# A change to a kernel

A Trainium2 kernel in raw Bass. Each change is traced through the code before it is run; then its result is given, and at the end why.

## The inputs

The reference program's inputs, by name, type and shape:

~~~text
x: float32 [8, 128, 256]
ctx_512: float32 [8, 128, 64]
L0_attn_in_proj_w: float32 [1024, 256]
L0_attn_conv_w: float32 [512, 4]
L0_attn_x_proj_w: float32 [160, 512]
L0_attn_dt_proj_w: float32 [512, 128]
L0_attn_dt_proj_b: float32 [512]
L0_attn_A_log: float32 [512, 16]
L0_attn_D: float32 [512]
L0_attn_out_proj_w: float32 [256, 512]
L0_xattn_Wq: float32 [2048, 256]
L0_xattn_w_kc_q: float32 [16, 128, 192]
L0_xattn_w_kc_kv: float32 [16, 128, 64]
L0_xattn_W_qr: float32 [16, 192, 64]
L0_xattn_W_kr: float32 [16, 64, 64]
L0_xattn_Wo: float32 [256, 2048]
L0_ffn_w_up: float32 [512, 256]
L0_ffn_w_down: float32 [256, 512]
~~~

## The kernel

This version passes the check below. Parts that the changes do not touch are left out, as marked.

~~~python
from contextlib import ExitStack
import numpy as np
import concourse.bass as bass
from concourse import mybir
F32 = mybir.dt.float32
BF16 = mybir.dt.bfloat16
ALU = mybir.AluOpType
ACT = mybir.ActivationFunctionType
AX = mybir.AxisListType
P = 128
T = 8
DM = 256
DI = 512
NST = 16
CONV = 4
RANK = 128
NH = 16
DQ = 192
HQ = DQ // 2
DC = 64
FF = 512
TOK = T * P
KM = DM // P
CI = DI // P
SA = 2
AG = NST // SA
# ... lines 27 to 33 stand in the diff
LN_EPS = 1e-5
Q_EPS = 1e-5
# ... lines 36 to 38 left out
LOG1P = ((-1.0091787944050354, 1.054368620450876), (0.085037870813565, 1.8093737199472424),
         (1.4305584042100898, 1.6479691307745081), (2.329466771417105, 0.6592544967069442))
def need(eng, sem, count):
    if isinstance(count, int) and count <= 0:
        return
# ... lines 44 to 50 stand in the diff
        def sem(name):
            return stack.enter_context(nc.semaphore(name))
        ps = stack.enter_context(nc.psum_tensor("ps", [P, 8, 512], F32))
        Mw = sb("Mw", [P, KM, 2, NH * HQ])
        Nw = sb("Nw", [P, G, 2, 4, P])
# ... lines 56 to 69 stand in the diff
        yT = sb("yT", [P, CI, P])
        x_t = sb("x_t", [P, DM])
        zs_t = sb("zs_t", [P, DI])
        ud_t = sb("ud_t", [P, DI])
        x1 = sb("x1", [P, DM])
# ... lines 75 to 81 stand in the diff
        fsum, wsc, rws = small[:, 0:2], small[:, 2:4], small[:, 4:6]
        neghalf = small[:, 6:7]
# ... lines 84 to 87 left out
        rsum = small[:, 36:40]
        qmax, qinv, deq = small[:, 40:41], small[:, 41:42], small[:, 43:44]
# ... lines 90 to 121 stand in the diff
        dA = reg_b[:, 8192:12288].rearrange("p (b n d) -> p b n d", b=RING, n=SA)
        delta_r = reg_c[:, 0:4096].rearrange("p (t d) -> p t d", t=T)
        du_r = reg_c[:, 4096:8192].rearrange("p (t d) -> p t d", t=T)
# ... lines 125 to 146 left out
        hT = carve(512).rearrange("p (k n) -> p k n", k=FF // P)
        x3 = carve(256)
# ... lines 149 to 168 stand in the diff
        st_x = sem("st_x"); st_z = sem("st_z"); st_u = sem("st_u")
        y2_s = sem("y2_s")
        op_s = sem("op_s"); ln1 = sem("ln1"); rs1 = sem("rs1"); x1_s = sem("x1_s")
        x1Tm = sem("x1Tm"); x1Te = sem("x1Te"); x1_out = sem("x1_out")
        ld_rope = sem("ld_rope"); ld_had = sem("ld_had")
# ... lines 174 to 180 left out
        t9m = sem("t9m"); t9e = sem("t9e"); t10m = sem("t10m"); q2c = sem("q2c"); q2_s = sem("q2_s")
        t11m = sem("t11m"); t11e = sem("t11e"); xr_s = sem("xr_s")
        t12m = sem("t12m"); ln3 = sem("ln3"); rs3 = sem("rs3")
        x3_s = sem("x3_s"); out_s = sem("out_s"); deq_s = sem("deq_s")
# ... lines 185 to 197 stand in the diff
        for kind, c in jobs:
            who = "act" if kind in by_act else "dve"
            tally[who] += 1
            freed[(kind, c)] = (who, tally[who])
        def pair(job):
# ... lines 203 to 212 stand in the diff
        @block.sync
# ... lines 214 to 259 stand in the diff
                need(sp, y2_s, t)
                sp.dma_start(zs_t[:, :], zs_dram[t]).then_inc(st_z, 16)
                need(sp, op_s, t)
                sp.dma_start(x_t[:, :].rearrange("p (k n) -> p k n", k=KM), x_tiles[t]).then_inc(st_x, 16)
# ... lines 264 to 274 stand in the diff
            sp.dma_start(had_s, had).then_inc(ld_had, 16)
            store_x1(T - 1)
# ... lines 277 to 292 left out
        def _(pe):
            def mm(o, l, r, start=True, stop=True):
                return pe.matmul(o, l, r, start=start, stop=stop)
            waited = set()
            def once(s, n):
                if (s.name, n) not in waited:
                    waited.add((s.name, n))
                    pe.wait_ge(s, n)
            for j, job in enumerate(jobs):
                kind, c = job
# ... lines 303 to 306 left out
                of = flat(job)
# ... lines 308 to 328 left out
                elif kind == "BCT":
                    pe.wait_ge(dve_free, freed[("BC", 0)][1])
                    once(ld["consts"], 16)
# ... lines 332 to 392 stand in the diff
                                 skip_group_check=True)
# ... lines 394 to 399 left out
            def state_sum(slot, count, last_state):
                pe.wait_ge(hc_s, count)
                for c in range(CI):
                    last = turn_onto(Y[:, c * P:(c + 1) * P], hc[:, slot, c * P:(c + 1) * P], False, last_state)
                last.then_inc(y_s, 1)
# ... lines 405 to 410 stand in the diff
                for k in range(KM):
                    last = turn_onto(ps[:, 6, k * P:(k + 1) * P], x_t[:, k * P:(k + 1) * P], False, True)
                last.then_inc(op_s, 1)
# ... lines 414 to 433 stand in the diff
                    pe.wait_ge(x1Te, t + 1)
                need(pe, ropem, k)
                for ab in range(2):
                    for c in range(QC):
                        col = (QC * g + c) * P
# ... lines 439 to 576 left out
        @block.scalar
# ... lines 578 to 589 stand in the diff
                take(("Z", p))
# ... lines 591 to 621 stand in the diff
                act.activation(ps[:, n % RING, :], dA[:, n // SA % RING, n % SA, :], ACT.Exp,
                               scale=-1.0).then_inc(da_s, 1)
# ... lines 624 to 676 stand in the diff
                    if n >= BEHIND:
# ... lines 678 to 687 stand in the diff
            def take_q(k, g):
                act.wait_ge(qmm, k + 1)
                need(act, smm, k - 1)
                act.activation(qk[:, g % 2].rearrange("p i n -> p (i n)"), ps[:, 2, 0:256], ACT.Copy).then_inc(qev, 1)
            def soft(k, g):
                act.wait_ge(mx, k + 1)
                need(act, ptm, k - 1)
                for h in range(HG):
                    last = act.activation(prob[:, g % 2, h, :], scores_of[:, h % 2, h // 2, :], ACT.Exp,
                                          bias=negm[:, g % 2, h:h + 1], accum_out=sums[:, g % 2, h:h + 1])
# ... lines 698 to 758 left out
        def _(pool):
            for i, (a, _) in enumerate(LOG1P):
                pool.memset(shift[:, i:i + 1], -a)
            pool.memset(neghalf, -0.5).then_inc(cst, 1)
# ... lines 763 to 769 stand in the diff
            hd = DC // 2
            cos = rkv_s[:, 0:1, :].to_broadcast([P, T, DC])
            pool.tensor_tensor(kv_rows[:, :, :], ctx_s, cos, ALU.mult).then_inc(kvp, 1)
# ... lines 773 to 775 left out
            pool.tensor_tensor(v[:, :, hd:DC], ctx_s[:, :, 0:hd],
                               rkv_s[:, 1:2, hd:DC].to_broadcast([P, T, hd]), ALU.mult).then_inc(kvp, 1)
            pool.wait_ge(kvp, 3)
            pool.tensor_tensor(kv_rows[:, :, :], kv_rows[:, :, :], v, ALU.add).then_inc(kvp, 1)
# ... lines 780 to 802 stand in the diff
                                   Abc[:, g * SA:(g + 1) * SA, :], ALU.mult).then_inc(arg_s, 1)
# ... lines 804 to 812 stand in the diff
            with pool.Fori(2, T) as t:
# ... lines 814 to 821 left out
            def keep_x2(t):
                pool.wait_ge(x2_s, t + 1)
                need(pool, ln3, 4 * t - 3)
                pool.sem_inc(pool_passed, 1)
                pool.tensor_copy(x2, x2_new).then_inc(xr_s, 1)
            def step_kv(t):
                need(pool, cxm, G * t)
# ... lines 829 to 834 stand in the diff
            def slots(t, proj, merge, ff):
# ... lines 836 to 855 left out
        def _(dve):
            def take(job):
                dve.wait_ge(pe_job, pos[job] + 1)
# ... lines 859 to 876 left out
            dve.tensor_reduce(fsum[:, 1:2], wdn_raw, AX.X, ALU.add, apply_absolute_value=True).then_inc(ffs, 1)
            take(("FF", 0))
            dve.tensor_scalar(wsc, flat(("FF", 0))[:, 0:2], 1.0 / (FF * DM), Q_EPS, ALU.mult,
                              ALU.max).then_inc(dve_free, 1)
# ... lines 881 to 941 stand in the diff
                return bc[:, bass.ds(t, 1), n:n + 1].rearrange("p t n -> p (t n)")
            def state_decay(t, n):
                dve.wait_ge(da_s, NST * (t - 1) + n + 1)
# ... lines 945 to 978 left out
            def scan_step(t):
                state_decay(t, 0)
                for n in range(NST):
                    if n < NST - 1:
                        state_decay(t, n + 1)
                    state_add(t, n)
                    if n == 3:
                        gate(t - 1)
                    elif n == 9:
                        norm1_stats(t - 1)
                    elif n == 11:
                        norm1(t - 1)
# ... lines 991 to 1102 left out
    return (np.repeat(np.sin(f), 2, axis=-1).astype(np.float32),
            np.repeat(np.cos(f), 2, axis=-1).astype(np.float32))
# ... lines 1105 to 1112 left out
def _constants():
# ... lines 1114 to 1116 left out
    rope_q = np.stack([np.stack([pick(cos[:, :HQ]), pick(cos[:, HQ:])], 1),
# ... lines 1118 to 1120 left out
    return {
        "ident_c": np.eye(P, dtype=np.float32),
# ... lines 1123 to 1128 stand in the diff
    from concourse.bass_utils import run_bass_kernel_spmd
# ... lines 1130 to 1133 left out
    cols = lambda v: c(v.reshape(CI, P).T)
    arrays = {
        "x_fm": _tiles(x.reshape(TOK, DM).T),
        "x_tiles": c(x.transpose(0, 2, 1).reshape(T, KM, P, P).transpose(0, 2, 1, 3)),
        "wx": _tiles(w_in[:DI].T),
        "wz": _tiles(w_in[DI:].T),
# ... lines 1140 to 1146 stand in the diff
        "w_q": _tiles(a["L0_xattn_Wq"]),
        "w_kcq": c(a["L0_xattn_w_kc_q"].transpose(1, 0, 2)),
# ... lines 1149 to 1151 left out
        "w_o": _tiles(a["L0_xattn_Wo"].T),
        "ctx_kv": c(a["ctx_512"].transpose(1, 0, 2)),
        "w_up": c(_tiles(a["L0_ffn_w_up"].T).reshape(P, -1)),
        "w_dn": c(_tiles(a["L0_ffn_w_down"].T).reshape(P, -1)),
        **_constants(),
    }
    nc = bacc.Bacc("TRN2", target_bir_lowering=False, num_devices=1)
    args = [nc.dram_tensor(n, v.shape, F32, kind="ExternalInput").ap() for n, v in arrays.items()]
# ... lines 1160 to 1165 stand in the diff
~~~

## The check

Each version is built for the chip and then run in the instruction-level simulator with its race detector on. The run must end, and the outputs must be finite and agree with the reference within bounds. A version can fail by a data race, a semaphore race, a deadlock, NaN or inf, wrong values, a read of memory that it has not written, or a refusal by the build. The simulator fills memory that was never written with NaN and refuses most reads of bytes that still belong to an earlier tile.

## Change 1, to the kernel above

~~~diff
--- before.py
+++ after.py
@@ -27,7 +27,10 @@
 NA = 4
 RING = 4
 WRING = 4
+MRING = 2 * (DM + DQ)
 BEHIND = 3
+PE_SIDE = (0, 4, 8, 10)
+ACT_SIDE = (5, 9, 13, 15)
 G = 4
 HG = NH // G
 QC = HG * HQ // P
@@ -44,7 +47,7 @@
     eng.wait_ge(sem, count)
 def decoder_layer(nc, x_fm, x_tiles, wx, wz, conv_w, w_xp, w_dt, b_dt, a_log, d_skip, w_out,
                   w_q, w_kcq, w_qr, w_kr, w_kckv, w_o, ctx_kv, w_up, w_dn,
-                  ident_c, rope_q, rope_kv, had, out, zs_dram, ud_dram, x1_dram):
+                  ident_c, rope_q, rope_kv, had, zeros, out, zs_dram, ud_dram, x1_dram, a_dram):
     with ExitStack() as stack:
         def sb(name, shape, dt=F32):
             return stack.enter_context(nc.sbuf_tensor(name, shape, dt))
@@ -56,14 +59,13 @@
         Pw = sb("Pw", [P, NH // 2, DM])
         ident = sb("ident", [P, P])
         identb = sb("identb", [P, P], BF16)
-        ones = sb("ones", [P, P])
         wupq = sb("wupq", [P, KM, FF], BF16)
         wdnq = sb("wdnq", [P, FF // P, DM], BF16)
         kvT = sb("kvT", [P, T, P])
         kv_rows = sb("kv_rows", [P, T, DC])
         x1T = sb("x1T", [P, KM, TOK])
         w_out_s = sb("w_out_s", [P, CI, DM])
-        reg_a = sb("reg_a", [P, 9216])
+        reg_a = sb("reg_a", [P, 8192])
         reg_b = sb("reg_b", [P, 12288])
         reg_c = sb("reg_c", [P, 8192])
         hc = sb("hc", [P, WRING, DI])
@@ -75,7 +77,7 @@
         bc = sb("bc", [P, T, 2 * NST])
         cb_n = sb("cb_n", [P, NST])
         convw_s = sb("convw_s", [P, CI, CONV])
-        bdt_s = sb("bdt_s", [P, CI])
+        mring = sb("mring", [P, 2, MRING])
         dsk_s = sb("dsk_s", [P, CI])
         rkv_s = sb("rkv_s", [P, 2, DC])
         small = sb("small", [P, 64])
@@ -90,32 +92,34 @@
         qmax2, qinv2, deq2 = small[:, 44:45], small[:, 45:46], small[:, 47:48]
         stats2, aggr2 = small[:, 48:54], small[:, 54:56]
         cb0 = small[:, 62:63]
+        spare = small[:, 63:64]
         veps2, rstd2 = small[:, 56:57], small[:, 57:58]
         shift = small[:, 58:62]
-        wq_s = reg_a[:, 0:4096].rearrange("p (h m) -> p h m", h=NH)
-        kcq_s = reg_a[:, 4096:7168].rearrange("p (h q) -> p h q", h=NH)
-        wqr_s = reg_a[:, 0:3072]
-        wkr_s = reg_a[:, 3072:4096]
-        wo_s = reg_a[:, 4096:8192].rearrange("p (h m) -> p h m", h=NH)
-        kckv_s = reg_a[:, 8192:9216]
+        mw_flat = Mw[:, :, :, :].rearrange("p k a n -> p (k a n)")
+        nw_flat = Nw[:, :, :, :, :].rearrange("p g a c n -> p (g a c n)")
+        pw_flat = Pw[:, :, :].rearrange("p a m -> p (a m)")
+        wo_s = mw_flat[:, 0:4096].rearrange("p (h m) -> p h m", h=NH)
+        kckv_s = mw_flat[:, 4096:5120]
+        wqr_s = mw_flat[0:DC, 0:3072]
+        wkr_s = mw_flat[0:DC, 3072:4096]
+        kvdup = mw_flat[:, 5120:6144].rearrange("p (t n) -> p t n", t=T)
         U = reg_b[:, 0:4096].rearrange("p (c n) -> p c n", c=CI)
-        E = reg_b[:, 4096:8192].rearrange("p (c n) -> p c n", c=CI)
-        RX = reg_b[:, 8192:12288].rearrange("p (c n) -> p c n", c=CI)
-        xT = reg_c[:, 0:2048].rearrange("p (k n) -> p k n", k=KM)
-        wx_s = reg_c[:, 2048:3072].rearrange("p (k n) -> p k n", k=KM)
-        wz_s = reg_c[:, 3072:4096].rearrange("p (k n) -> p k n", k=KM)
-        dtr = reg_c[:, 4096:5120]
-        wxp_s = reg_c[:, 5120:5760].rearrange("p (c n) -> p c n", c=CI)
-        zs_st = reg_c[:, 6144:8192].rearrange("p (b n) -> p b n", b=2)
+        E = reg_b[:, 4096:6144].rearrange("p (s n) -> p s n", s=2)
+        ud_st = reg_b[:, 8192:10240].rearrange("p (s n) -> p s n", s=2)
+        squares = [reg_b[:, o:o + 1024] for o in (6144, 7168, 10240, 11264)]
+        xT = nw_flat[:, 0:2048].rearrange("p (k n) -> p k n", k=KM)
+        wx_s = nw_flat[:, 2048:3072].rearrange("p (k n) -> p k n", k=KM)
+        wz_s = nw_flat[:, 3072:4096].rearrange("p (k n) -> p k n", k=KM)
+        dtr = pw_flat[:, 0:1024]
+        wxp_s = pw_flat[:, 1024:1664].rearrange("p (c n) -> p c n", c=CI)
+        zs_st = x1T[:, :, :]
+        bdt_bc = mring[:, 0:1, 0:DI]
+        ones = x1[:, 0:P]
+        a_c = x1[:, P:P + NST * DI // P]
         wdt_s = zs_t[:, :]
         bcT = x_t[:, :]
         diag_d = ud_t[:, :].rearrange("p (c n) -> p c n", c=CI)
-        squares = [x1T[:, 0, :], x1T[:, 1, :]] + [
-            Pw[:, 4 * i:4 * i + 4, :].rearrange("p a m -> p (a m)") for i in range(2)]
-        ud_st = Nw[:, :, :, :, :].rearrange("p g a c n -> p (g a c n)").rearrange(
-            "p (c t n) -> p c t n", c=CI, t=T)
         wup_raw, wdn_raw = kvT[:, :, :].rearrange("p t n -> p (t n)"), hc[:, 2:4, :].rearrange("p s d -> p (s d)")
-        kvdup = hc[:, 0:2, :].rearrange("p s d -> p (s d)").rearrange("p (t n) -> p t n", t=T)
         ctx_s = yT[:, :, :].rearrange("p c n -> p (c n)").rearrange("p (t d) -> p t d", t=T)
         Abc = reg_a[:, 0:NST * DI].rearrange("p (n d) -> p n d", n=NST)
         H = reg_b[:, 0:NST * DI].rearrange("p (n d) -> p n d", n=NST)
@@ -149,20 +153,20 @@
         xh = carve(256)
         qb16 = carve(256).bitcast(BF16)
         qT16 = carve(256).bitcast(BF16).rearrange("p (k n) -> p k n", k=FF // P)
-        names = ("xT xT2 wx wz small1 xp a1 a2 a3 ffw ctx consts wout abc0 abc1 abc2 abc3").split()
+        names = ("xT xT2 wx wz convw dsk bdt alog xp wqr wo ffw ctx consts wout zero abc0 abc1 abc2 abc3 m0 m1").split()
         ld = {n: sem("ld_" + n) for n in names}
         pe_job = sem("pe_job")
         act_free = sem("act_free")
         dve_free = sem("dve_free")
         tap3 = sem("tap3"); conv_s = sem("conv_s"); silu_s = sem("silu_s")
-        abs_s = sem("abs_s"); exp_s = sem("exp_s")
+        abs_s = sem("abs_s"); exp_s = sem("exp_s"); ae_s = sem("ae_s"); a_out = sem("a_out")
         soft_s = sem("soft_s"); sqr_s = sem("sqr_s")
-        delta_s = sem("delta_s"); du_s = sem("du_s"); diagd_s = sem("diagd_s")
-        z_out = [sem(f"z_out{i}") for i in range(2)]; ud_out = sem("ud_out")
+        delta_s = sem("delta_s"); diagd_s = sem("diagd_s")
+        z_out = [sem(f"z_out{i}") for i in range(2)]; ud_out = [sem(f"ud_out{i}") for i in range(2)]
+        side_m = sem("side_m"); side_e = sem("side_e")
         kvp = sem("kvp"); kv_ready = sem("kv_ready")
-        nzero = sem("nzero"); wzero = sem("wzero"); cst = sem("cst")
+        cst = sem("cst")
         ffs = sem("ffs"); ffq = sem("ffq")
-        abc_s = sem("abc_s")
         dve_passed = sem("dve_passed"); pool_passed = sem("pool_passed"); act_passed = sem("act_passed")
         arg_s = sem("arg_s"); da_s = sem("da_s"); dah_s = sem("dah_s"); h_s = sem("h_s")
         cb_s = sem("cb_s"); hc_s = sem("hc_s"); y_s = sem("y_s"); udm = sem("udm")
@@ -185,13 +189,13 @@
         lev_s = sem("lev_s"); lev2_s = sem("lev2_s"); xh_s = sem("xh_s")
         def row(kind, *cs):
             return [(kind, c) for c in cs]
-        def turns(*cs):
-            return [(kind, c) for c in cs for kind in ("TDELTA", "TDU")]
-        jobs = row("X", *range(CI)) + row("Z", 0, 1) + row("FF", 0) + row("DTR", 0)
-        jobs += row("DT", *range(CI)) + row("BC", 0) + row("UD", *range(CI)) + row("BCT", 0) + row("M", 0, 1, 2, 3)
-        jobs += row("Z", 2, 3) + row("M", 4, 5, 6, 7)
-        jobs += row("KV", 0) + turns(0) + row("N", *range(QC)) + turns(1, 2, 3) + row("P", 0, 1)
-        by_act = ("Z", "DTR", "N", "P", "TDELTA", "TDU", "UD")
+        jobs = row("X", *range(CI)) + row("Z", 0) + row("DTR", 0) + row("FF", 0) + row("DT", 0, 1) + row("BC", 0)
+        jobs += row("DT", 2) + row("BCT", 0) + row("DT", 3) + row("UD", 0, 1, 2) + row("Z", 1, 2, 3) + row("UD", 3)
+        jobs += row("TU", *range(T // 2))
+        by_act = ("Z", "DTR", "UD")
+        side = row("KV", 0, 1) + row("P", *range(4)) + row("N", *range(2 * QC)) + row("M", *range(NH))
+        side_pos = {job: j for j, job in enumerate(side)}
+        per_step = len(side) // (T - 1)
         pos = {job: j for j, job in enumerate(jobs)}
         freed = {}
         tally = {"act": 0, "dve": 0}
@@ -203,10 +207,8 @@
             return ps[:, 2 * (pos[job] % 4):2 * (pos[job] % 4) + 2, :]
         def flat(job):
             return pair(job).rearrange("p a n -> p (a n)")
-        def query_products(p, i):
-            h = 2 * p + i
-            return (Mw[:, :, :, h * HQ:(h + 1) * HQ],
-                    pair(("M", p))[:, i, 0:2 * DQ].rearrange("p (k a j) -> p k a j", k=KM, a=2))
+        def side_bank(job):
+            return ps[:, 5 + 2 * (side_pos[job] % 2), :]
         scores_of = ps[:, 3:6:2, 0:256].rearrange("p e (i n) -> p e i n", i=2)
         context_of = ps[:, 7, 256:512]
         block = stack.enter_context(nc.Block())
@@ -214,46 +216,60 @@
         def _(sp):
             sp.dma_start(wx_s, wx).then_inc(ld["wx"], 16)
             sp.dma_start(xT[:, :, 0:512], x_fm[:, :, 0:512]).then_inc(ld["xT"], 16)
+            sp.dma_start(a_c, a_log.rearrange("n d -> (n d)").rearrange("(p j) -> p j", p=P)).then_inc(ld["alog"], 16)
             sp.dma_start(xT[:, :, 512:TOK], x_fm[:, :, 512:TOK]).then_inc(ld["xT2"], 16)
-            sp.dma_start(convw_s[:, :, :], conv_w).then_inc(ld["small1"], 16)
-            sp.dma_start(bdt_s[:, :], b_dt).then_inc(ld["small1"], 16)
-            sp.dma_start(dsk_s[:, :], d_skip).then_inc(ld["small1"], 16)
+            sp.dma_start(convw_s[:, :, :], conv_w).then_inc(ld["convw"], 16)
             sp.dma_start(wz_s, wz).then_inc(ld["wz"], 16)
             sp.dma_start(ident[:, :], ident_c).then_inc(ld["consts"], 16)
+            sp.dma_start(dsk_s[:, :], d_skip).then_inc(ld["dsk"], 16)
             sp.dma_start(wxp_s, w_xp).then_inc(ld["xp"], 16)
             sp.dma_start(wdt_s, w_dt).then_inc(ld["xp"], 16)
+            sp.dma_start(wup_raw, w_up).then_inc(ld["ffw"], 16)
+            sp.dma_start(wdn_raw, w_dn).then_inc(ld["ffw"], 16)
+            sp.wait_ge(ae_s, 1)
+            sp.dma_start(a_dram.rearrange("n d -> (n d)").rearrange("(p j) -> p j", p=P), a_c).then_inc(a_out, 16)
+            sp.dma_start(bdt_bc, b_dt.partition_broadcast(P)).then_inc(ld["bdt"], 16)
             sp.dma_start(ctx_s, ctx_kv).then_inc(ld["ctx"], 16)
             sp.dma_start(rkv_s[:, :, :], rope_kv).then_inc(ld["ctx"], 16)
-            sp.dma_start(wup_raw, w_up).then_inc(ld["ffw"], 16)
-            sp.dma_start(wdn_raw, w_dn).then_inc(ld["ffw"], 16)
-            sp.dma_start(wq_s, w_q).then_inc(ld["a1"], 16)
-            sp.dma_start(kcq_s, w_kcq).then_inc(ld["a1"], 16)
+            sp.wait_ge(a_out, 16)
+            for g in range(NST // NA):
+                sp.dma_start(Abc[:, g * NA:(g + 1) * NA, :],
+                             a_dram[g * NA:(g + 1) * NA].rearrange("n d -> (n d)").partition_broadcast(P)
+                             ).then_inc(ld[f"abc{g}"], 16)
             sp.dma_start(w_out_s[:, :, :], w_out).then_inc(ld["wout"], 16)
+            sp.dma_start(wo_s, w_o).then_inc(ld["wo"], 16)
+            sp.dma_start(kckv_s, w_kckv).then_inc(ld["wo"], 16)
             def store_gates(p):
                 sp.wait_ge(act_free, freed[("Z", p)][1])
                 sp.dma_start(zs_dram[:, :, p * P:(p + 1) * P].rearrange("t d b -> d t b"),
                              zs_st[:, p % 2, :].rearrange("p (t b) -> p t b", t=T)).then_inc(z_out[p % 2], 16)
+            def store_skip(p):
+                sp.wait_ge(act_free, freed[("UD", p)][1])
+                sp.dma_start(ud_dram[2 * p:2 * p + 2].rearrange("t b d -> b t d"),
+                             ud_st[:, p % 2, :].rearrange("p (t d) -> p t d", t=2)).then_inc(ud_out[p % 2], 16)
+            def load_m(m):
+                s = m % 2
+                if m == 0:
+                    sp.wait_ge(dve_free, freed[("DT", T // 2 - 1)][1])
+                if m >= 2:
+                    sp.wait_ge(side_m, side_pos[("M", 2 * m - 3)] + 1)
+                sp.dma_start(mring[:, s, 0:2 * DM], w_q[:, 2 * m:2 * m + 2, :]).then_inc(ld[f"m{s}"], 16)
+                sp.dma_start(mring[:, s, 2 * DM:MRING], w_kcq[:, 2 * m:2 * m + 2, :]).then_inc(ld[f"m{s}"], 16)
             store_gates(0)
-            store_gates(1)
-            for c in range(CI):
-                sp.wait_ge(act_free, freed[("UD", c)][1])
-                sp.dma_start(ud_dram[:, :, c * P:(c + 1) * P].rearrange("t b d -> b t d"),
-                             ud_st[:, c]).then_inc(ud_out, 16)
-            store_gates(2)
-            store_gates(3)
-            sp.wait_ge(pe_job, pos[("M", NH // 2 - 1)] + 1)
-            sp.dma_start(wqr_s[0:DC], w_qr).then_inc(ld["a2"], 16)
-            sp.dma_start(wkr_s[0:DC], w_kr).then_inc(ld["a2"], 16)
-            sp.dma_start(wo_s, w_o).then_inc(ld["a3"], 16)
-            sp.dma_start(kckv_s, w_kckv).then_inc(ld["a3"], 16)
-            for g in range(NST // NA):
-                sp.wait_ge(pe_job, pos[("N", QC - 1) if g < 2 else ("P", 1)] + 1)
-                sp.dma_start(Abc[:, g * NA:(g + 1) * NA, :],
-                             a_log[g * NA:(g + 1) * NA].rearrange("n d -> (n d)").partition_broadcast(P)
-                             ).then_inc(ld[f"abc{g}"], 16)
+            store_skip(0)
+            store_skip(1)
+            store_skip(2)
+            for p in range(1, CI):
+                store_gates(p)
+            store_skip(3)
+            sp.wait_ge(pe_job, pos[("Z", CI - 1)] + 1)
+            sp.dma_start(nw_flat, zeros).then_inc(ld["zero"], 16)
+            load_m(0)
+            load_m(1)
             for o in z_out:
                 sp.wait_ge(o, 16 * (CI // 2))
-            sp.wait_ge(ud_out, 16 * CI)
+            for o in ud_out:
+                sp.wait_ge(o, 16 * (T // 4))
             def stage(t):
                 need(sp, udm, t)
                 sp.dma_start(ud_t[:, :], ud_dram[t]).then_inc(st_u, 16)
@@ -264,11 +280,21 @@
             def store_x1(t):
                 sp.wait_ge(x1_s, t + 1)
                 sp.dma_start(x1_dram[t], x1[:, :]).then_inc(x1_out, 16)
-            sp.wait_ge(pe_job, pos[("BCT", 0)] + 1)
+            sp.wait_ge(pe_job, pos[("UD", T // 2 - 1)] + 1)
             stage(0)
-            with sp.Fori(1, T) as t:
+            for t in range(1, T):
                 stage(t)
+                for m in range(2, NH // 2):
+                    if side_pos[("M", 2 * m - 3)] // per_step == t - 1 and side_pos[("M", 2 * m - 3)] % per_step < 2:
+                        load_m(m)
                 store_x1(t - 1)
+                if t == 1:
+                    sp.wait_ge(side_m, side_pos[("P", 3)] + 1)
+                    sp.dma_start(wqr_s, w_qr).then_inc(ld["wqr"], 16)
+                    sp.dma_start(wkr_s, w_kr).then_inc(ld["wqr"], 16)
+                for m in range(2, NH // 2):
+                    if side_pos[("M", 2 * m - 3)] // per_step == t - 1 and side_pos[("M", 2 * m - 3)] % per_step >= 2:
+                        load_m(m)
             sp.wait_ge(arg_s, AG * (T - 1))
             sp.wait_ge(da_s, NST * (T - 1))
             sp.dma_start(reg_a[:, 0:1536], rope_q).then_inc(ld_rope, 16)
@@ -332,61 +358,67 @@
                     for i in range(2):
                         last = pe.transpose(of[:, i * P:(i + 1) * P], bcT[:, i * P:(i + 1) * P], ident[:, :])
                 elif kind == "DTR":
-                    pe.wait_ge(silu_s, CI)
                     once(ld["xp"], 32)
-                    for half in range(2):
-                        for k in range(CI):
+                    for k in range(CI):
+                        pe.wait_ge(silu_s, k + 1)
+                        for half in range(2):
                             last = mm(o[:, half, :], wxp_s[:, k, 0:RANK],
                                       U[:, k, half * 512:(half + 1) * 512], k == 0, k == CI - 1)
                 elif kind == "DT":
                     once(act_free, freed[("DTR", 0)][1])
-                    for half in range(2):
-                        last = mm(o[:, half, :], wdt_s[:, c * P:(c + 1) * P],
-                                  dtr[:, half * 512:(half + 1) * 512])
-                elif kind == "M":
-                    once(ld["a1"], 32)
                     for i in range(2):
-                        h = 2 * c + i
-                        for k in range(KM):
-                            last = mm(o[:, i, k * DQ:(k + 1) * DQ], wq_s[:, h, k * P:(k + 1) * P],
-                                      kcq_s[:, h, :])
+                        t = 2 * c + i
+                        last = mm(o[:, i, :], dtr[:, t * P:(t + 1) * P], wdt_s)
                 elif kind == "FF":
                     pe.wait_ge(ffs, 2)
                     pe.wait_ge(cst, 2)
                     last = mm(of[:, 0:2], ones[:, :], fsum)
                 elif kind == "UD":
                     once(diagd_s, CI)
-                    for t in range(T):
-                        last = mm(of[:, t * P:(t + 1) * P], U[:, c, t * P:(t + 1) * P], diag_d[:, c, :])
-                elif kind in ("TDELTA", "TDU"):
+                    for i in range(2):
+                        t = 2 * c + i
+                        for k in range(CI):
+                            last = mm(o[:, i, k * P:(k + 1) * P], U[:, k, t * P:(t + 1) * P], diag_d[:, k, :])
+                elif kind == "TU":
                     once(ld["consts"], 16)
-                    s, src = {"TDELTA": (delta_s, RX), "TDU": (du_s, E)}[kind]
-                    pe.wait_ge(s, c + 1)
-                    for t in range(T):
-                        last = pe.transpose(of[:, t * P:(t + 1) * P], src[:, c, t * P:(t + 1) * P],
-                                            ident[:, :])
+                    for i in range(2):
+                        t = 2 * c + i
+                        for k in range(CI):
+                            last = pe.transpose(o[:, i, k * P:(k + 1) * P], U[:, k, t * P:(t + 1) * P], ident[:, :])
+                last.then_inc(pe_job, 1)
+            pe.wait_ge(dve_free, freed[("TU", T // 2 - 1)][1])
+            def side_job(j):
+                job = side[j]
+                kind, c = job
+                o = side_bank(job)
+                need(pe, side_e, j - 1)
+                if kind == "KV":
+                    once(kv_ready, 2)
+                    for i in range(T // 2):
+                        last = pe.transpose(o[:, i * P:(i + 1) * P], kvdup[:, c * (T // 2) + i, :], ident[:, :])
+                elif kind == "P":
+                    once(ld["wo"], 32)
+                    for i in range(2):
+                        for e in range(2):
+                            h = 2 * (2 * c + i) + e
+                            last = mm(o[e * DC:(e + 1) * DC, i * DM:(i + 1) * DM],
+                                      kckv_s[:, h * DC:(h + 1) * DC], wo_s[:, h, :])
                 elif kind == "N":
-                    once(ld["a2"], 32)
-                    once(wzero, 1)
-                    for g in range(G):
+                    once(ld["wqr"], 32)
+                    for i in range(2):
                         for ab in range(2):
-                            i = 2 * g + ab
-                            col = ab * NH * HQ + (QC * g + c) * P
-                            last = mm(of[:, i * P:(i + 1) * P], wqr_s[:, col:col + P],
-                                      wkr_s[:, (HG * g + c) * DC:(HG * g + c + 2) * DC])
-                elif kind == "P":
-                    once(ld["a3"], 32)
-                    for i in range(4):
-                        for e in range(2):
-                            h = 2 * (4 * c + i) + e
-                            last = mm(of[e * DC:(e + 1) * DC, i * DM:(i + 1) * DM],
-                                      kckv_s[:, h * DC:(h + 1) * DC], wo_s[:, h, :])
-                elif kind == "KV":
-                    pe.wait_ge(kv_ready, 2)
-                    for t in range(T):
-                        last = pe.transpose(of[:, t * P:(t + 1) * P], kvdup[:, t, :], ident[:, :])
-                last.then_inc(pe_job, 1)
-            pe.wait_ge(act_free, freed[("TDU", CI - 1)][1])
+                            g = 2 * (c % 2) + i
+                            col = ab * NH * HQ + (QC * g + c // 2) * P
+                            last = mm(o[:, (2 * i + ab) * P:(2 * i + ab + 1) * P], wqr_s[:, col:col + P],
+                                      wkr_s[:, (HG * g + c // 2) * DC:(HG * g + c // 2 + 2) * DC])
+                elif kind == "M":
+                    m = c // 2
+                    once(ld[f"m{m % 2}"], 32 * (m // 2 + 1))
+                    w = mring[:, m % 2, :]
+                    for k in range(KM):
+                        last = mm(o[:, k * DQ:(k + 1) * DQ], w[:, c % 2 * DM + k * P:c % 2 * DM + (k + 1) * P],
+                                  w[:, 2 * DM + c % 2 * DQ:2 * DM + (c % 2 + 1) * DQ])
+                last.then_inc(side_m, 1)
             Y = ps[:, 4, :]
             def turn_onto(o, src, start, stop):
                 return pe.matmul(o, src, ident[:, :], start=start, stop=stop, is_transpose=True,
@@ -405,6 +437,7 @@
             def out_proj(t):
                 pe.wait_ge(y2_s, t + 1)
                 need(pe, x1_s, t)
+                need(pe, x1Te, t)
                 for c in range(CI):
                     mm(ps[:, 6, 0:DM], yT[:, c, :], w_out_s[:, c, :], c == 0, c == CI - 1)
                 pe.wait_ge(st_x, 16 * (t + 1))
@@ -414,20 +447,22 @@
             def turn_x1(t):
                 pe.wait_ge(x1_s, t + 1)
                 for k in range(KM):
-                    last = pe.transpose(ps[:, 7, k * P:(k + 1) * P], x1[:, k * P:(k + 1) * P], ident[:, :])
+                    last = pe.transpose(ps[:, 6, DM + k * P:DM + (k + 1) * P], x1[:, k * P:(k + 1) * P], ident[:, :])
                 last.then_inc(x1Tm, 1)
             skip_sum(0)
             state_sum(0, 1, True)
-            pe.wait_ge(act_free, freed[("P", 1)][1])
             pe.wait_ge(ld["wout"], 16)
-            with pe.Fori(1, T) as t:
+            for t in range(1, T):
                 skip_sum(t)
                 for n in range(NST):
                     state_sum((n + 1) % WRING, NST * (t - 1) + n + 2, n == NST - 1)
+                    if n in PE_SIDE:
+                        side_job(per_step * (t - 1) + PE_SIDE.index(n))
                     if n == 3:
                         out_proj(t - 1)
                     elif n == 11:
                         turn_x1(t - 1)
+            pe.wait_ge(side_e, len(side))
             def project(t, g):
                 k = G * t + g
                 if g == 0:
@@ -578,12 +613,16 @@
         def _(act):
             def take(job):
                 act.wait_ge(pe_job, pos[job] + 1)
-            act.wait_ge(ld["small1"], 48)
-            for c in range(CI):
+            act.wait_ge(ld["alog"], 16)
+            act.activation(a_c, a_c, ACT.Exp).then_inc(ae_s, 1)
+            act.wait_ge(cst, 1)
+            act.activation(spare, neghalf, ACT.Silu).then_inc(act_passed, 1)
+            act.wait_ge(ld["convw"], 16)
+            def last_tap(c):
                 take(("X", c))
                 act.activation(U[:, c, :], flat(("X", c)), ACT.Copy,
                                scale=convw_s[:, c, CONV - 1:CONV]).then_inc(tap3, 1)
-            for c in range(CI):
+            def gated(c):
                 act.wait_ge(dve_free, freed[("X", c)][1])
                 act.activation(U[:, c, :], U[:, c, :], ACT.Silu).then_inc(silu_s, 1)
             def gates(p):
@@ -591,31 +630,36 @@
                 if p >= 2:
                     act.wait_ge(z_out[p % 2], 16)
                 act.activation(zs_st[:, p % 2, :], flat(("Z", p)), ACT.Silu).then_inc(act_free, 1)
+            last_tap(0)
+            last_tap(1)
+            gated(0)
+            last_tap(2)
+            gated(1)
+            last_tap(3)
+            gated(2)
             gates(0)
-            gates(1)
+            gated(3)
             take(("DTR", 0))
             act.activation(dtr, flat(("DTR", 0)), ACT.Copy).then_inc(act_free, 1)
-            for c in range(CI):
-                take(("DT", c))
-                act.activation(E[:, c, :], flat(("DT", c)), ACT.Abs, bias=bdt_s[:, c:c + 1]).then_inc(abs_s, 1)
-            def squares_of(c):
-                act.wait_ge(abs_s, c + 1)
-                act.activation(E[:, c, :], E[:, c, :], ACT.Exp, scale=-1.0).then_inc(exp_s, 1)
-                act.wait_ge(exp_s, c + 1)
+            def step_pair(buf, p):
+                return buf[:, 2 * p:2 * p + 2, :].rearrange("p t d -> p (t d)")
+            def squares_of(p):
+                e = E[:, p % 2, :]
+                act.wait_ge(dve_free, freed[("DT", p)][1])
+                need(act, delta_s, p - 1)
+                act.activation(e, step_pair(delta_r, p), ACT.Abs).then_inc(abs_s, 1)
+                act.wait_ge(abs_s, p + 1)
+                act.activation(e, e, ACT.Exp, scale=-1.0).then_inc(exp_s, 1)
+                act.wait_ge(exp_s, p + 1)
                 for i in range(len(LOG1P)):
-                    if c >= 1:
-                        act.wait_ge(soft_s, 5 * (c - 1) + (5 if i == 0 else i + 1))
-                    act.activation(squares[i], E[:, c, :], ACT.Square, bias=shift[:, i:i + 1]).then_inc(sqr_s, 1)
-            def turned(kind, c):
-                dst = {"TDELTA": delta_r, "TDU": du_r}.get(kind)
-                dst = ud_st[:, c] if kind == "UD" else dst[:, :, c * P:(c + 1) * P]
-                take((kind, c))
-                act.activation(dst, flat((kind, c)).rearrange("p (t n) -> p t n", t=T),
-                               ACT.Copy).then_inc(act_free, 1)
-            def exp_of_a(i):
-                act.wait_ge(ld[f"abc{i}"], 16)
-                v = Abc[:, i * NA:(i + 1) * NA, :]
-                act.activation(v, v, ACT.Exp).then_inc(abc_s, 1)
+                    if p >= 1:
+                        act.wait_ge(soft_s, 5 * (p - 1) + (5 if i == 0 else i + 1))
+                    act.activation(squares[i], e, ACT.Square, bias=shift[:, i:i + 1]).then_inc(sqr_s, 1)
+            def skips(p):
+                take(("UD", p))
+                if p >= 2:
+                    act.wait_ge(ud_out[p % 2], 16)
+                act.activation(ud_st[:, p % 2, :], flat(("UD", p)), ACT.Copy).then_inc(act_free, 1)
             def decay(t, n):
                 act.wait_ge(arg_s, AG * (t - 1) + n // SA + 1)
                 need(act, h_s, NST * (t - 1) + n + 1 - RING)
@@ -624,53 +668,57 @@
             def weigh(t, n):
                 act.wait_ge(h_s, NST * (t - 1) + n + 1)
                 need(act, y_s, NST * (t - 1) + n + 2 - WRING)
-                act.sem_inc(act_passed, 1)
                 s = NST + n
                 act.activation(hc[:, (n + 1) % WRING, :], H[:, n, :], ACT.Copy,
-                               scale=bc[:, bass.ds(t, 1), s:s + 1].rearrange("p t n -> p (t n)")
-                               ).then_inc(hc_s, 1)
-            act.wait_ge(cst, 1)
+                               scale=bc[:, t, s:s + 1]).then_inc(hc_s, 1)
             squares_of(0)
-            for c in range(CI):
-                turned("UD", c)
+            skips(0)
             squares_of(1)
+            skips(1)
+            skips(2)
+            squares_of(2)
+            gates(1)
             gates(2)
             gates(3)
-            squares_of(2)
-            for o in z_out:
-                act.wait_ge(o, 16 * (CI // 2))
-            turned("TDELTA", 0)
-            turned("TDU", 0)
-            act.wait_ge(nzero, 1)
+            skips(3)
+            squares_of(3)
+            act.wait_ge(cb_s, 2)
+            act.wait_ge(dve_free, freed[("TU", 0)][1])
+            act.activation(hc[:, 0, :], du_r[:, 0, :], ACT.Copy, scale=cb0).then_inc(hc_s, 1)
+            def take_x1(t):
+                act.wait_ge(x1Tm, t + 1)
+                act.activation(x1T[:, :, bass.ts(t, P)],
+                               ps[:, 6, DM:2 * DM].rearrange("p (k n) -> p k n", k=KM), ACT.Copy).then_inc(x1Te, 1)
             nv = Nw[:, :, :, :, :].rearrange("p g a c n -> p (g a) c n")
             lo, hi = slice(0, DC), slice(DC, P)
             pieces = {0: [((0, 96), 0, lo, lo), ((96, 128), 0, hi, hi)],
                       1: [((0, 64), 1, hi, lo), ((64, 128), 2, lo, hi)],
                       2: [((0, 32), 3, lo, lo), ((32, 64), 3, hi, hi), ((64, 128), 3, hi, hi)]}
-            for c in range(QC):
-                if c == 1:
-                    squares_of(3)
-                take(("N", c))
-                src = flat(("N", c)).rearrange("p (x n) -> p x n", n=P)
-                for (p0, p1), tile, dst, frm in pieces[c]:
-                    last = act.activation(nv[p0:p1, :, tile, dst], src[p0:p1, :, frm], ACT.Copy)
-                last.then_inc(act_free, 1)
-            for c in range(1, CI):
-                turned("TDELTA", c)
-                turned("TDU", c)
-            act.wait_ge(cb_s, 2)
-            act.wait_ge(act_free, freed[("TDU", CI - 1)][1])
-            act.activation(hc[:, 0, :], du_r[:, 0, :], ACT.Copy, scale=cb0).then_inc(hc_s, 1)
-            for q in range(2):
-                take(("P", q))
-                act.activation(Pw[:, 4 * q:4 * q + 4, :].rearrange("p a m -> p (a m)"),
-                               flat(("P", q)), ACT.Copy).then_inc(act_free, 1)
-            def take_x1(t):
-                act.wait_ge(x1Tm, t + 1)
-                act.activation(x1T[:, :, bass.ts(t, P)],
-                               ps[:, 7, 0:DM].rearrange("p (k n) -> p k n", k=KM), ACT.Copy).then_inc(x1Te, 1)
-            for i in range(NST // NA):
-                exp_of_a(i)
+            def take_side(j):
+                job = side[j]
+                kind, c = job
+                o = side_bank(job)
+                act.wait_ge(side_m, j + 1)
+                if kind == "KV":
+                    if c == 0:
+                        act.wait_ge(ffq, 2)
+                    last = act.activation(kvT[:, c * (T // 2):(c + 1) * (T // 2), :].rearrange("p t n -> p (t n)"), o,
+                                          ACT.Copy)
+                elif kind == "P":
+                    last = act.activation(pw_flat[:, c * 2 * DM:(c + 1) * 2 * DM], o, ACT.Copy)
+                elif kind == "N":
+                    if c == 0:
+                        act.wait_ge(ld["zero"], 16)
+                    src = o.rearrange("p (x n) -> p x n", n=P)
+                    for (p0, p1), tile, dst, frm in pieces[c // 2]:
+                        last = act.activation(nv[p0:p1, 4 * (c % 2):4 * (c % 2) + 4, tile, dst], src[p0:p1, :, frm],
+                                              ACT.Copy)
+                elif kind == "M":
+                    if c == 0:
+                        act.wait_ge(side_m, side_pos[("N", 2 * QC - 1)] + 1)
+                    last = act.activation(Mw[:, :, :, c * HQ:(c + 1) * HQ],
+                                          o[:, 0:2 * DQ].rearrange("p (k a j) -> p k a j", k=KM, a=2), ACT.Copy)
+                last.then_inc(side_e, 1)
             def scan_step(t, carried):
                 for n in range(NST):
                     decay(t, n)
@@ -678,10 +726,11 @@
                         weigh(t, n - BEHIND)
                     elif carried:
                         weigh(t - 1, NST + n - BEHIND)
+                    if n in ACT_SIDE:
+                        take_side(per_step * (t - 1) + ACT_SIDE.index(n))
                 take_x1(t - 1)
-            scan_step(1, False)
-            with act.Fori(2, T) as t:
-                scan_step(t, True)
+            for t in range(1, T):
+                scan_step(t, t > 1)
             for n in range(BEHIND):
                 weigh(T - 1, NST + n - BEHIND)
             take_x1(T - 1)
@@ -763,7 +812,7 @@
             pool.memset(ones[:, :], 1.0).then_inc(cst, 1)
             pool.wait_ge(ld["consts"], 16)
             pool.tensor_copy(identb[:, :], ident[:, :]).then_inc(cst, 1)
-            pool.wait_ge(ld["small1"], 48)
+            pool.wait_ge(ld["dsk"], 16)
             for c in range(CI):
                 pool.tensor_scalar(diag_d[:, c, :], ident[:, :], dsk_s[:, c:c + 1], None, ALU.mult).then_inc(diagd_s, 1)
             pool.wait_ge(ld["ctx"], 32)
@@ -780,23 +829,9 @@
             pool.wait_ge(kvp, 4)
             for e in range(2):
                 pool.tensor_copy(kvdup[:, :, e * DC:(e + 1) * DC], kv_rows[:, :, :]).then_inc(kv_ready, 1)
-            def delta_u(c):
-                pool.wait_ge(soft_s, 5 * c + 5)
-                pool.wait_ge(dve_free, freed[("DT", c)][1])
-                pool.tensor_tensor(RX[:, c, :], RX[:, c, :], E[:, c, :], ALU.add).then_inc(delta_s, 1)
-                pool.wait_ge(delta_s, c + 1)
-                pool.tensor_tensor(E[:, c, :], RX[:, c, :], U[:, c, :], ALU.mult).then_inc(du_s, 1)
-            delta_u(0)
-            pool.wait_ge(ud_out, 16 * CI)
-            pool.memset(Nw[:, :, :, :, :], 0.0).then_inc(nzero, 1)
-            pool.wait_ge(pe_job, pos[("M", NH // 2 - 1)] + 1)
-            pool.wait_ge(nzero, 1)
-            pool.memset(reg_a[DC:P, 0:4096], 0.0).then_inc(wzero, 1)
-            pool.wait_ge(wzero, 1)
-            delta_u(1)
-            delta_u(2)
             def arg(t, g):
-                pool.wait_ge(abc_s, g * SA // NA + 1)
+                if isinstance(t, int) and t == 1:
+                    pool.wait_ge(ld[f"abc{g * SA // NA}"], 16)
                 need(pool, da_s, NST * (t - 1) + SA * (g + 1 - RING))
                 pool.sem_inc(pool_passed, 1)
                 pool.tensor_tensor(dA[:, g % RING], delta_r[:, bass.ds(t, 1), :].to_broadcast([P, SA, DI]),
@@ -804,9 +839,14 @@
             def rstd_of(v, r, s, n, o):
                 pool.wait_ge(s, n)
                 pool.tensor_tensor(r, v, neghalf, ALU.pow).then_inc(o, 1)
-            pool.wait_ge(act_free, freed[("TDELTA", CI - 1)][1])
+            pool.wait_ge(delta_s, 1)
+            for o in ud_out:
+                pool.wait_ge(o, 16 * (T // 4))
             def scan_step(t):
                 for g in range(AG):
+                    if isinstance(t, int) and t == 1 and g == 2:
+                        pool.wait_ge(soft_s, 5 * (T // 2))
+                        pool.wait_ge(delta_s, T // 2)
                     arg(t, g)
                 rstd_of(veps, rstd, ln1, 3 * t, rs1)
             scan_step(1)
@@ -829,6 +869,8 @@
                 pool.sem_inc(pool_passed, 1)
                 pool.tensor_copy(kv_step, kv_rows[:, bass.ds(t, 1), :].rearrange("p t d -> p (t d)")).then_inc(kvs_s, 1)
             def step_kT(t):
+                if isinstance(t, int) and t == 0:
+                    pool.wait_ge(side_e, 2)
                 need(pool, smm, G * t)
                 pool.sem_inc(pool_passed, 1)
                 pool.tensor_copy(kvT_step, kvT[:, bass.ds(t, 1), :].rearrange("p t n -> p (t n)")).then_inc(kts_s, 1)
@@ -881,61 +923,64 @@
             dve.wait_ge(dve_free, freed[("FF", 0)][1])
             dve.reciprocal(rws, wsc).then_inc(ffs, 1)
             dve.wait_ge(ffs, 3)
-            n = 3
-            for i, (raw, dst) in enumerate(((wup_raw, wupq[:, :, :]), (wdn_raw, wdnq[:, :, :]))):
+            def ternary(i, raw, dst):
+                n = 3 + 2 * i
                 dve.tensor_scalar(raw, raw, rws[:, i:i + 1], -1.0, ALU.mult, ALU.max).then_inc(ffs, 1)
                 dve.wait_ge(ffs, n + 1)
                 dve.tensor_scalar(raw, raw, 1.0, ROUND, ALU.min, ALU.add).then_inc(ffs, 1)
                 dve.wait_ge(ffs, n + 2)
                 dve.tensor_scalar(dst.rearrange("p k n -> p (k n)"), raw, -ROUND, None, ALU.add).then_inc(ffq, 1)
-                n += 2
-            def take_query_products(p):
-                take(("M", p))
-                for i in range(2):
-                    last = dve.tensor_copy(*query_products(p, i))
-                last.then_inc(dve_free, 1)
-            def softplus(c):
+            def biased(p):
+                take(("DT", p))
+                dve.tensor_tensor(delta_r[:, 2 * p:2 * p + 2, :], pair(("DT", p)),
+                                  bdt_bc.to_broadcast([P, 2, DI]), ALU.add).then_inc(dve_free, 1)
+            def step_pair(buf, p):
+                return buf[:, 2 * p:2 * p + 2, :].rearrange("p t d -> p (t d)")
+            def softplus(p):
                 acc = squares[0]
+                e = E[:, p % 2, :]
                 for i, (_, b) in enumerate(LOG1P):
-                    dve.wait_ge(sqr_s, len(LOG1P) * c + i + 1)
+                    dve.wait_ge(sqr_s, len(LOG1P) * p + i + 1)
                     if i == 0:
                         dve.tensor_scalar(acc, acc, b * b, LOG1P_LEAD, ALU.add, ALU.mult).then_inc(soft_s, 1)
                     else:
                         dve.scalar_tensor_tensor(acc, squares[i], b * b, acc, ALU.add, ALU.mult).then_inc(soft_s, 1)
-                    dve.wait_ge(soft_s, 5 * c + i + 1)
-                dve.tensor_tensor(E[:, c, :], E[:, c, :], acc, ALU.mult).then_inc(soft_s, 1)
-            for c in range(CI):
-                dve.wait_ge(abs_s, c + 1)
-                dve.tensor_scalar(RX[:, c, :], flat(("DT", c)), bdt_s[:, c:c + 1], 0.0, ALU.add,
-                                  ALU.max).then_inc(dve_free, 1)
+                    dve.wait_ge(soft_s, 5 * p + i + 1)
+                dve.tensor_tensor(e, e, acc, ALU.mult).then_inc(soft_s, 1)
+                dve.wait_ge(soft_s, 5 * p + 5)
+                delta = step_pair(delta_r, p)
+                dve.scalar_tensor_tensor(delta, delta, 0.0, e, ALU.max, ALU.add).then_inc(delta_s, 1)
+            def step_inputs(p):
+                take(("TU", p))
+                dve.wait_ge(delta_s, p + 1)
+                dve.tensor_tensor(step_pair(du_r, p), flat(("TU", p)), step_pair(delta_r, p), ALU.mult
+                                  ).then_inc(dve_free, 1)
+            dve.wait_ge(ld["bdt"], 16)
+            biased(0)
+            biased(1)
             take(("BC", 0))
             dve.tensor_copy(bcT, flat(("BC", 0))[:, 0:2 * P]).then_inc(dve_free, 1)
-            softplus(0)
+            ternary(0, wup_raw, wupq[:, :, :])
+            biased(2)
             take(("BCT", 0))
             dve.tensor_copy(bc[:, :, :].rearrange("p (j i) n -> p i j n", i=2),
                             flat(("BCT", 0))[:, 0:2 * P].rearrange("p (i j n) -> p i j n", i=2, n=2 * NST)
                             ).then_inc(dve_free, 1)
+            biased(3)
+            softplus(0)
             dve.wait_ge(dve_free, freed[("BCT", 0)][1])
             dve.tensor_tensor(cb_n[:, :], bc[:, 0, 0:NST], bc[:, 0, NST:2 * NST], ALU.mult).then_inc(cb_s, 1)
-            for p in range(4):
-                take_query_products(p)
+            ternary(1, wdn_raw, wdnq[:, :, :])
             dve.wait_ge(cb_s, 1)
             dve.tensor_reduce(cb0, cb_n[:, :], AX.X, ALU.add).then_inc(cb_s, 1)
             softplus(1)
-            for p in range(4, NH // 2):
-                take_query_products(p)
-            take(("KV", 0))
-            dve.wait_ge(ffq, 2)
-            dve.tensor_copy(kvT[:, :, :].rearrange("p t n -> p (t n)"), flat(("KV", 0))).then_inc(dve_free, 1)
+            step_inputs(0)
             softplus(2)
+            step_inputs(1)
             softplus(3)
-            dve.wait_ge(soft_s, 5 * CI)
-            dve.wait_ge(delta_s, CI - 1)
-            dve.tensor_tensor(RX[:, CI - 1, :], RX[:, CI - 1, :], E[:, CI - 1, :], ALU.add).then_inc(delta_s, 1)
-            dve.wait_ge(delta_s, CI)
-            dve.wait_ge(du_s, CI - 1)
-            dve.tensor_tensor(E[:, CI - 1, :], RX[:, CI - 1, :], U[:, CI - 1, :], ALU.mult).then_inc(du_s, 1)
-            dve.wait_ge(act_free, freed[("TDU", CI - 1)][1])
+            step_inputs(2)
+            step_inputs(3)
+            dve.wait_ge(dve_free, freed[("TU", T // 2 - 1)][1])
             def step_du(t):
                 return du_r[:, bass.ds(t, 1), :].rearrange("p t d -> p (t d)")
             def step_b(t, n):
@@ -1123,6 +1168,7 @@
         "rope_q": np.ascontiguousarray(rope_q.reshape(P, -1).astype(np.float32)),
         "rope_kv": np.ascontiguousarray(np.stack([ck, sk], 1).astype(np.float32)),
         "had": _hadamard(P),
+        "zeros": np.zeros((P, G * 2 * 4 * P), np.float32),
     }
 def kernel(**inputs):
     import concourse.bacc as bacc
@@ -1140,7 +1186,7 @@
         "conv_w": _tiles(a["L0_attn_conv_w"]),
         "w_xp": _tiles(a["L0_attn_x_proj_w"].T),
         "w_dt": c(a["L0_attn_dt_proj_w"].T),
-        "b_dt": cols(a["L0_attn_dt_proj_b"]),
+        "b_dt": c(a["L0_attn_dt_proj_b"]),
         "a_log": c(a["L0_attn_A_log"].T),
         "d_skip": cols(a["L0_attn_D"]),
         "w_out": _tiles(a["L0_attn_out_proj_w"].T),
@@ -1160,6 +1206,7 @@
     args.append(nc.dram_tensor("out", (T, P, DM), F32, kind="ExternalOutput").ap())
     args += [nc.dram_tensor(n, (T, P, w), F32, kind="Internal").ap()
              for n, w in (("zs_dram", DI), ("ud_dram", DI), ("x1_dram", DM))]
+    args.append(nc.dram_tensor("a_dram", (NST, DI), F32, kind="Internal").ap())
     decoder_layer(nc, *args)
     r = run_bass_kernel_spmd(nc, [arrays], core_ids=[0])
     return r.results[0]["out"]
~~~

### Trace

**Step 1, inventory by hunk.**
- Constants: `MRING` = 2·(256+192) = 896, `PE_SIDE`, `ACT_SIDE`. Signature: `zeros`, `a_dram`.
- SBUF: `ones` and `bdt_s` go, `reg_a` shrinks to 8192, `mring` arrives, and views move onto `Mw`, `Nw`, `Pw`, `x1T`, `x1`.
- Semaphores: loads renamed; `ae_s`, `a_out`, `side_m`, `side_e`, a pair `ud_out`.
- Jobs: a new preamble list, plus `side`, run inside the scan through banks 5 and 7.
- SP: A goes through `a_dram`; `load_m`; unrolled stage loop with a `wqr` load at `t == 1`.
- PE: new DT, UD, TU forms; `side_job`; `turn_x1` moves to bank 6, columns 256:512.
- ACT: preamble reordered; `take_side`.
- Pool: memsets and `delta_u` removed; waits on `delta_s`, `soft_s`.
- DVE: `biased`, `softplus`, `step_inputs`; M and KV copies removed.
- Host: `zeros`, unreshaped `b_dt`, internal `a_dram`.

**Step 2, space.** Does SBUF still fit? Bytes per partition: Mw 24576, Nw 16384, Pw 8192, ident 512, identb 256, wupq and wdnq 4096, kvT 4096, kv_rows 2048, x1T 8192, w_out 4096, regions 32768+49152+32768, hc 8192, yT 2048, x_t 1024, zs_t and ud_t 4096, x1 1024, bc 1024, cb_n and convw 128, mring 7168, dsk 16, rkv 512, small 256. The sum is 212,624. The Trainium skill gives about 208 KiB usable, so about 200 bytes remain. Whether `carve` used the removed tail of `reg_a` is in left-out lines.

**Step 3, small aliases.** `ones` is `x1[:, 0:128]` and `a_c` is `x1[:, 128:192]`, which are disjoint. `a_c` is loaded, exponentiated after `ld["alog"]`, and stored after `ae_s`. Abc reads `a_dram` after `sp.wait_ge(a_out, 16)`. `bdt_bc` occupies mring slot 0; `load_m(0)` overwrites it only after `freed[("DT", 3)]`. `xT` shares Nw with the zeros; that DMA waits for the last Z matmul on `pe_job`. These are closed by those waits.

**Step 4, preamble counts.** Positions are X 0–3, Z0 4, DTR 5, FF 6, DT0 and DT1 7–8, BC 9, DT2 10, BCT 11, DT3 12, UD0–2 13–15, Z1–3 16–18, UD3 19, TU0–3 20–23. DVE frees X, FF, DT0, DT1, BC, DT2, BCT, DT3, TU in that same order. ACT frees Z0, DTR, UD0–2, Z1–3, UD3 in that order. Hence every `freed` count denotes the intended job. SP's gate and skip stores interleave without a cycle: `gates(3)` needs store 1, which waits only for count 6.

**Step 5, PSUM at the preamble's end.** TU0 holds banks 0–1, TU1 2–3, TU2 4–5, TU3 6–7. PE enters the scan after `freed[("TU", T // 2 - 1)]`, so banks 4–7 are covered. ACT waits only for `freed[("TU", 0)]`, then runs `decay(1, 0)`, `(1, 1)`, `(1, 2)`. The last writes bank 2 after `arg_s` reaches 2. Is TU1's read by DVE ordered before that?

**Step 6, following that question.** `squares_of(3)` last needs `soft_s` 15, the end of `softplus(2)`'s product; `step_inputs(1)` comes later on DVE. Pool's arg for g = 0 and 1 needs `delta_s` 1, `ud_out`, and `ld["abc0"]`; only g = 2 waits for `soft_s` 20. No printed wait therefore orders `step_inputs(1)` before `decay(1, 2)` or `(1, 3)`. In expected timing four 1024-wide squares on ACT fall between `soft_s` 15 and the decay, while DVE needs only two operations. ACT's wait on `dve_free` would probably happen with TU1's increment already present. The order is missing, though an overlap is unlikely.

**Step 7, side counts.** KV has 2 jobs, P 4, N 6 (QC = 3), M 16, giving 28, with `per_step` 4. Step t runs jobs 4(t−1) to 4(t−1)+3 after n = 0, 4, 8, 10. ACT takes them at n = 5, 9, 13, 15, after `weigh` of 2, 6, 10, 12. Each PE job needs only weigh 0, 4, 8, 10 by then, so PE and ACT do not block one another. `need(pe, side_e, j - 1)` asks for job j−2 in the same bank to be evacuated, which fits two banks.

**Step 8, `load_m`.** For m = 2, M 1 has position 13: t = 4, remainder 1. The load is issued before `store_x1(3)`, and its first reader, position 16, is in step 5. For m = 3, position 15 falls after PE's n = 10 in step 4, and SP reaches it after x1 of step 3. Both precede `stage(5)` without needing step 5.

**Step 9, the `wqr` load.** P 3 has position 5. So `sp.wait_ge(side_m, side_pos[("P", 3)] + 1)` waits for 6. Position 5 is 4·1 + 1: step t = 2, after n = 4. Step 1 raises `side_m` only to 4 (KV0, KV1, P0, P1). The wait sits under `if t == 1`, after `stage(1)` and `store_x1(0)`, and before the loop reaches `stage(2)`.

Does PE step 2 need `stage(2)`? It begins with `skip_sum(2)`. `stage(t)` waits for `udm` t, then loads `ud_t` from `ud_dram[t]` and raises `st_u`. Stage 0 precedes the loop and `skip_sum(0)` precedes PE's loop, so the indices match. `skip_sum`'s body is left out, but `st_u` is the completion signal of the row it consumes; without that wait the row would be read unfinished.

With that wait, PE needs `st_u` 48 before step 2's first state sum. SP issued 32 worth and sits on `side_m` 6. PE cannot issue jobs 4 and 5, so `side_m` remains 4. The cycle is closed: SP waits for PE in step 2, and PE waits for SP's `stage(2)`. No other printed call issues `side_job` or `stage(2)`.

**Step 10, remaining places.** `turn_x1` in bank 6 follows `x1_s`, and `out_proj` now waits for `x1Te` before restarting that bank. `zs_st` in `x1T` is released through SP's `z_out` waits ahead of `stage(0)`. Nw's zeros are awaited by ACT before the N copies, and M's copies into Mw wait for the last N matmul.

**Step 11, weighing.** Two findings stand. The unordered reuse of banks 2–3 comes earlier in time, but it needs an unlikely schedule or a detector that judges by minimum counts. The SP wait at `t == 1` is expected to stop every schedule in step 2. The forecast is a hang with SP at `side_m` 6 and PE at `skip_sum(2)`; a reported race on bank 2 is the main alternative.

Verdict before the run: it deadlocks (chance of passing: 4 in 100).

### Result

The version failed with a data race.

~~~text
PsumBankConflict: PSUM bank conflict (core 0): Activation WRITE(ps) and the earlier PE WRITE(ps) both use PSUM bank 2, partitions 0-31, and nothing orders them: the earlier instruction is PE instruction #111 and engine Activation is only synchronized with PE instructions through #107.
Prior Instruction I-367 :  PE Matmult out=[dt.float32@ps_set+1408:[[4096, 128], [1, 128]]] in=[dt.float32@ident_set:[[128, 128], [1, 128]], dt.float32@reg_b_set+3328:[[12288, 128], [1, 128]]] start_tensor_calc=True stop_tensor_calc=True is_transpose=True tile_size=(128, 128) tile_position=(0, 0) 
Current Instruction I-1997 : ACT Activation wait:S[arg_s]>=2 out=[dt.float32@ps_set+1024:[[4096, 128], [1, 512]]] in=[dt.float32@reg_b_set+9216:[[12288, 128], [1, 512]], 0, -1, 0] func=ActivationFunctionType.Exp  update:S[da_s]++1
~~~

## Trying a fix

Steps 5 and 6 found it: PE #111 is TU1's transpose into bank 2, #107 ends TU0, and I-1997 is `decay(1, 2)`. ACT needs TU3's `dve_free` count, which covers all four scan banks. Step 9's SP cycle is broken by `wqr` loading between `stage(2)` and `store_x1(1)`.

~~~diff
--- before.py
+++ after.py
@@ -288,9 +288,9 @@
                     if side_pos[("M", 2 * m - 3)] // per_step == t - 1 and side_pos[("M", 2 * m - 3)] % per_step < 2:
                         load_m(m)
-                store_x1(t - 1)
-                if t == 1:
+                if t == 2:
                     sp.wait_ge(side_m, side_pos[("P", 3)] + 1)
                     sp.dma_start(wqr_s, w_qr).then_inc(ld["wqr"], 16)
                     sp.dma_start(wkr_s, w_kr).then_inc(ld["wqr"], 16)
+                store_x1(t - 1)
                 for m in range(2, NH // 2):
                     if side_pos[("M", 2 * m - 3)] // per_step == t - 1 and side_pos[("M", 2 * m - 3)] % per_step >= 2:
@@ -684,5 +684,5 @@
             squares_of(3)
             act.wait_ge(cb_s, 2)
-            act.wait_ge(dve_free, freed[("TU", 0)][1])
+            act.wait_ge(dve_free, freed[("TU", T // 2 - 1)][1])
             act.activation(hc[:, 0, :], du_r[:, 0, :], ACT.Copy, scale=cb0).then_inc(hc_s, 1)
             def take_x1(t):
~~~

TU3's release puts every preamble use of banks 0 to 3 before the first decay, and `step_inputs(3)` needs nothing that ACT issues later. In step 2, `stage(2)` can finish after `out_proj(1)` at n = 3, `side_m` reaches 6 at n = 4, and N's first job needs `wqr` only at n = 8. No space or count changes. The risk is a further fault in the left-out scratch or tail lines. Chance of passing: 72 in 100.

The patched version passed the check.

The run confirms both hunks together, neither alone and not on a chip. The patch cures the race with more order than needed: "ACT needs TU3's `dve_free` count" overstates, since TU1's count already covers banks 0 to 3. ACT's first `hc` copy and decays lose their overlap with `step_inputs(2)` and `step_inputs(3)`. The `wqr` load stays, one step later. Its cycle rested on a likely `st_u` wait in the left-out `skip_sum` and never ran unpatched.

## Why change 1 failed

The deciding rule is that something must order two engines that access the same PSUM bank in the same 32-partition quadrant; the message names both, and the rule stands on the Trainium skill's PSUM page. In the kernel before the change, the last preamble job in banks 2 and 3 was `("P", 1)`, at position 41, which ACT evacuated itself before its decays. The change made TU1 the last one there and gave its read to DVE.

The rule for the hang is that an in-order queue must not wait for a count that a later instruction of its own makes possible. `side_m` 6 comes in step 2, so its wait has to stand behind the loads that PE needs to reach job 5 in that step.

A chip has the same gap on the bank: a collision, or Exp values overwriting TU1 before DVE reads it. Timing may hide it; this was not run on a chip.

The trace in hindsight. Step 11 went wrong. Step 6 had found the exact pair of jobs and wrote "No printed wait therefore orders `step_inputs(1)` before `decay(1, 2)`". Step 11 then discounted it: "it needs an unlikely schedule or a detector that judges by minimum counts". The check states that a race detector is on, and such a detector judges by waits, not by likely timing, so the missing order was enough. The place in the program also settled the rank: `decay(1, 2)` is in step 1, while the hang of step 9 needs step 2.

Step 9's arithmetic recounts correctly: P3 at position 5 needs `side_m` 6 and step 1 gives 4. The hang is likely real but was never run, since the race stopped the first version and the patched version moved the wait. The pass shows that the moved load can be met, not that the old place hangs. The counts of steps 4, 7 and 8 hold, as does step 2's total of 212,624 bytes.

To carry over. When a change moves the evacuation of a PSUM bank from one engine to another, check, bank by bank, that the engine that next uses that bank is ordered after the new reader, by a wait on its count or by a chain of waits. A missing order counts as a race however improbable the overlap, and it outranks a hang met later in the program. Mend both, since the first failure hides the second.
